# A change to a kernel

A Trainium2 kernel in Tile for eight cores. Each change is traced through the code before it is run; then its result is given, and at the end why.

## The inputs

From the reference program:

~~~python
kernel_name = 'mk_prb_d1_jaxref_r8_21286a'
~~~

The reference program's inputs, by name, type and shape, before any split over the cores:

~~~text
L0_attn_x: bfloat16 [4, 1024, 128]
L0_attn_Wqkv: bfloat16 [128, 384]
L0_attn_Wproj: bfloat16 [128, 128]
L0_ffn_Wg: bfloat16 [128, 512]
L0_ffn_bg: bfloat16 [512]
L0_ffn_Wu: bfloat16 [128, 512]
L0_ffn_bu: bfloat16 [512]
L0_ffn_Wd: bfloat16 [512, 128]
L0_ffn_bd: bfloat16 [128]
L0_ffn_Wq: bfloat16 [128, 512]
L0_ffn_keys: bfloat16 [4, 64, 2, 64]
L0_ffn_down_embed: bfloat16 [512, 128]
L0_ffn_up_embed: bfloat16 [512, 128]
~~~

## The kernel

This version passes the check below. Parts that the changes do not touch are left out, as marked.

~~~python
import numpy as np
import ml_dtypes
import concourse.bass as bass
import concourse.tile as tile
from concourse import mybir
BF = mybir.dt.bfloat16
F32 = mybir.dt.float32
I32 = mybir.dt.int32
ALU = mybir.AluOpType
ACTF = mybir.ActivationFunctionType
AX = mybir.AxisListType
ET = mybir.EngineType
NH, DH, C = 16, 8, 128
T = 1024
NKT = 8
# ... lines 16 to 19 left out
def _tables():
    bf = ml_dtypes.bfloat16
    hm = (np.arange(128)[:, None] // DH == np.arange(NH)[None, :]).astype(np.float32)
# ... lines 23 to 25 left out
    fr = np.arange(T, dtype=np.float32)[None, :] * inv[:, None]
    cos = np.tile(np.repeat(np.cos(fr), 2, axis=0), (NH, 1))
    sin = np.tile(np.repeat(np.sin(fr), 2, axis=0), (NH, 1))
    rope = np.stack([cos, sin], axis=1)
    par = np.repeat(np.array([[0.0], [1.0]], np.float32), NH, axis=1)
    return con.astype(bf), rope.astype(bf), par.astype(bf)
def kernel(tc: tile.TileContext, ins: dict, outs: list) -> None:
# ... lines 33 to 38 left out
    eng = {ET.PE, ET.Activation, ET.DVE, ET.Pool, ET.SP}
# ... lines 40 to 47 left out
    ):
# ... lines 49 to 54 left out
        ident = con[:, 0:128]
        hm = con[:, 128 : 128 + NH]
        hm8 = con[:, 128 + NH : 136 + NH]
        wqkv = cp.tile([128, 384], BF, name="wqkv")
# ... lines 59 to 63 left out
        rope = cp.tile([128, 2, T], BF, name="rope")
# ... lines 65 to 92 left out
        eps = cp.tile([128, 1], F32, name="eps")
        nc.gpsimd.memset(eps[:], 1e-5)
        xnT = cp.tile([128, T + 8], BF, name="xnT")
        nc.gpsimd.memset(xnT[:, 0:1], 0.0)
        vaug = cp.tile([128, NKT, NH, 9], BF, name="vaug")
        nc.gpsimd.memset(vaug[:, :, :, 8:9], 1.0)
        pz = [cp.tile([128, NH, 128], BF, name=f"pz{i}") for i in range(2)]
        wrot = cp.tile([128, 256], BF, name="wrot")
        hmx = cp.tile([128, 8, 128], BF, name="hmx")
        dact = cp.tile([128, 1], F32, name="dact")
# ... lines 103 to 113 left out
        downT = cp.tile([128, 4, 128], BF, name="downT")
        wqT = cp.tile([128, 4, 128], BF, name="wqT")
        keysT = cp.tile([128, 256], BF, name="keysT")
        wqs = cp.tile([128, 4, 128], BF, name="wqs")
        wqk = cp.tile([128, 512], BF, name="wqk")
        bcol = cp.tile([128, 8], F32, name="bcol")
# ... lines 120 to 138 left out
        for kt in range(4):
            bst(kt)
        for kt in range(4):
# ... lines 142 to 147 left out
        nc.vector.scalar_tensor_tensor(out=nmr[:, 0:1], in0=mv[:, 0, 0:1], scalar=-1.0, in1=rstd[:, 0:1], op0=ALU.mult, op1=ALU.mult)
        bst(7)
        for kt in range(4, 8):
            bag(kt)
        norm(3, nc.gpsimd)
        pd = msp.tile([128, 4, 128], BF, name="pd", tag="ms")
        for c in range(4):
            nc.tensor.transpose(out=pd[:, c, :], in_=down[:, c, :], identity=ident)
        nc.scalar.copy(out=downT[:], in_=pd[:])
        norm_act(0)
        sq(1)
        nc.scalar.activation(out=dact[:], in_=eps[:], func=ACTF.Silu)
        norm(1, nc.vector)
        norm(2, nc.vector)
        rcp(1)
        norm(7, nc.gpsimd)
        norm(4, nc.vector)
        norm(5, nc.vector)
        norm(6, nc.vector)
        nc.gpsimd.tensor_copy(out=wqs[:].rearrange("d h (p n) -> d p h n", p=2), in_=wq[:].rearrange("d (p h n) -> d p h n", p=2, h=4))
        heat(3)
        pts = [yap.tile([128, 4, 128], BF, name="pt", tag="ya") for _ in range(2)]
        for kt in (0, 1, 2, 3):
            nc.tensor.transpose(out=pts[0][:, kt, :], in_=xn[:, kt, :], identity=ident)
        heat(1)
        for kt in (4, 5, 6, 7):
            nc.tensor.transpose(out=pts[1][:, kt % 4, :], in_=xn[:, kt, :], identity=ident)
        pk = msp.tile([128, 2, 128], BF, name="pk", tag="ms")
        for a in range(2):
            nc.tensor.transpose(out=pk[:, a, :], in_=keys[:, a, :], identity=ident)
        pw = scp.tile([128, 4, 128], BF, name="pw", tag="sc")
        for h in range(4):
            nc.tensor.transpose(out=pw[:, h, :], in_=wqs[:, h, :], identity=ident)
        heat(3)
        for hf, pr_ in enumerate((par_dve, par_act)):
            ov_ = xnT[:, bass.ds(hf * 4 + 1 - pr_, 1024)].rearrange("c (p k) -> c k p", k=8)[:, 0:4, :]
            if hf == 0:
                nc.vector.tensor_copy(out=ov_, in_=pts[0][:])
            else:
                nc.scalar.copy(out=ov_, in_=pts[1][:])
        nc.vector.tensor_copy(out=wqT[:], in_=pw[:])
        nc.scalar.copy(out=keysT[:], in_=pk[:].rearrange("p a b -> p (a b)"))
        xoT = xnT[:, 0:T].rearrange("c (i two) -> c i two", two=2)[:, :, 1]
        nc.gpsimd.tensor_copy(out=bcol[:], in_=bgu[:])
        nc.gpsimd.tensor_copy(out=hmx[:], in_=hm8.unsqueeze(2).to_broadcast([128, 8, 128]))
        nc.gpsimd.tensor_copy(out=vaug[0:1, 0, :, 8], in_=parow[:])
        for z_ in pz:
            nc.gpsimd.memset(z_[:, :, 0:64], 0.0)
        act = cp.tile([128, 4, 512], BF, name="act")
        se = cp.tile([128, 4, 512], BF, name="se")
        rq = rope[:].rearrange("c s (i two) -> c s i two", two=2)
        q1 = wp.tile([128, 512], BF, name="q1")
        q2 = wp.tile([128, 512], BF, name="q2")
        qr = cp.tile([128, 512], BF, name="qr")
        k1 = wp.tile([128, 1024], BF, name="k1")
        k2 = wp.tile([128, 1024], BF, name="k2")
        kT = cp.tile([128, T], BF, name="kT")
        qz = cp.tile([128, 8, 512], BF, name="qz")
        wg4 = wg[:].rearrange("d (m a) -> d a m", a=4)
        wu4 = wu[:].rearrange("d (m a) -> d a m", a=4)
        sgs = {}
        pus = {}
        def do_ht(c):
            ph = msp.tile([128, 512], F32, name="ph", tag="ms")
            nc.tensor.matmul(ph[:], lhsT=downT[:, c, :], rhs=xoT, start=True, stop=True)
            nc.scalar.activation(out=se[:, c, :], in_=ph[:], func=ACTF.Silu)
        def do_g(c):
            pg = msp.tile([128, 512], F32, name="pg", tag="ms")
            nc.tensor.matmul(pg[:], lhsT=wg4[:, c, :], rhs=xoT, start=True, stop=True)
            sg = cp.tile([128, 512], BF, name=f"sg{c}")
            nc.scalar.activation(out=sg[:], in_=pg[:], func=ACTF.Silu, bias=bcol[:, c : c + 1])
            sgs[c] = sg
        def u_mm(c):
            pus[c] = msp.tile([128, 512], F32, name="pu", tag="ms")
            nc.tensor.matmul(pus[c][:], lhsT=wu4[:, c, :], rhs=xoT, start=True, stop=True)
        def u_ev(c):
            nc.vector.scalar_tensor_tensor(out=act[:, c, :], in0=pus[c][:], scalar=bcol[:, 4 + c : 5 + c], in1=sgs[c][:], op0=ALU.add, op1=ALU.mult)
        def do_qz(g, e):
            s = slice(g * 128, g * 128 + 128)
            e.tensor_tensor(out=qz[:, :, s], in0=qr[:, s].unsqueeze(1).to_broadcast([128, 8, 128]), in1=hmx[:], op=ALU.mult)
        def k_mm(hf, ka, kb):
            s = slice(hf * 512, hf * 512 + 512)
            nc.tensor.matmul(ka, lhsT=wqkv[:, 128:256], rhs=xnT[:, s], start=True, stop=True)
            nc.tensor.matmul(kb, lhsT=wrot[:, 128:256], rhs=xnT[:, s], start=True, stop=True)
        def k_rope(hf, ka, kb):
            s = slice(hf * 512, hf * 512 + 512)
            nc.vector.tensor_tensor(out=k1[:, s], in0=ka, in1=rope[:, 0, s], op=ALU.mult)
            nc.vector.tensor_tensor(out=k2[:, s], in0=kb, in1=rope[:, 1, s], op=ALU.mult)
            nc.vector.tensor_tensor(out=kT[:, s], in0=k1[:, s], in1=k2[:, s], op=ALU.add)
        def v_mm(hf, pv):
            for j in range(4):
                kt = hf * 4 + j
# ... lines 240 to 280 stand in the diff
        ffn = cp.tile([128, 4, C], F32, name="ffn")
        S = [dict() for _ in range(4)]
        def xo_g(g):
            return xnT[:, g * 256 : g * 256 + 256].rearrange("c (i two) -> c i two", two=2)[:, :, 1]
        def e0(g):
            d = S[g]
            sim = msp.tile([128, 8, 64], F32, name="sim", tag="ms")
            nc.tensor.matmul(sim[:].rearrange("p a b -> p (a b)"), lhsT=xo_g(g), rhs=wqk[:], start=True, stop=True)
            d["sim"] = sim
# ... lines 290 to 299 stand in the diff
            nc.vector.tensor_tensor(out=cen[:, 288:352].rearrange("p (h k) -> p h k", h=8), in0=mx[:], in1=mxb.to_broadcast([128, 8, 8]), op=ALU.subtract)
# ... lines 301 to 342 stand in the diff
        def e4(g, h):
            d = S[g]
            e2_ = d["E"][:, h].rearrange("p a b -> p (a b)")
# ... lines 346 to 352 stand in the diff
            d = S[g]
            W4 = d["W"][:].rearrange("p h (m a) -> p h a m", a=4)
            gT = [msp.tile([128, 4, 64], F32, name="gT", tag="ms") for _ in range(2)]
            for c in range(4):
                for h in range(4):
                    for r in range(2):
                        rs_ = slice(r * 64, r * 64 + 64)
                        nc.tensor.matmul(gT[r][:, c, :], lhsT=W4[rs_, h, c, :], rhs=con[rs_, r * 64 : r * 64 + 64], start=(h == 0), stop=(h == 3))
# ... lines 361 to 367 stand in the diff
            d["A"] = A
        def e6(g):
            d = S[g]
            tsl = slice(g * 128, g * 128 + 128)
            po = msp.tile([128, 128], F32, name="po", tag="ms")
            for c in range(4):
                nc.tensor.matmul(po[:], lhsT=act[:, c, tsl], rhs=wd[:, c, :], start=(c == 0), stop=False)
            for c in range(4):
                nc.tensor.matmul(po[:], lhsT=d["A"][:, c, :], rhs=up[:, c, :], start=False, stop=(c == 3))
            d["po"] = po
        def e6a(g):
            nc.vector.tensor_tensor(out=ffn[:, g, :], in0=S[g]["po"][:], in1=xb[:, g, :], op=ALU.add)
        ysl = cp.tile([128, 4, NH, DH], BF, name="ysl")
        flag = cp.tile([128, 1], I32, name="flag")
        G = {}
        def gd_pool():
            nc.gpsimd.memset(ysl[:], 0.0)
        def gd0():
            mqk = cp.tile([128, 2], F32, name="mqk")
            nc.vector.tensor_reduce(out=mqk[:, 0:1], in_=qr[:], axis=AX.X, op=ALU.max, apply_absolute_value=True)
# ... lines 388 to 400 stand in the diff
            with tc.If(rv > 0):
                cm = cp.tile([128, 256], BF, name="cm")
                nc.gpsimd.memset(cm[:], 0.0)
                nc.gpsimd.affine_select(out=cm[:], in_=cm[:], pattern=[[-1, 256]], compare_op=ALU.is_ge, fill=-1e30, base=1, channel_multiplier=2)
                pad = cp.tile([1, NH], BF, name="pad")
                nc.gpsimd.tensor_scalar(out=pad[:], in0=parow[:], scalar1=1e30, scalar2=-1e30, op0=ALU.mult, op1=ALU.add)
                on1 = cp.tile([1, 128], BF, name="on1")
                nc.gpsimd.memset(on1[:], 1.0)
                with tc.For_i(0, NH, 1) as h:
                    qh = wp.tile([128, 4, 128], BF, name="qh")
                    nc.vector.tensor_tensor(out=qh[:], in0=qr[:].rearrange("c (g q) -> c g q", g=4), in1=con[:, bass.ds(h + 128, 1)].unsqueeze(2).to_broadcast([128, 4, 128]), op=ALU.mult)
                    for g in range(4):
                        n = 256 * (g + 1)
                        halves = [(a, min(512, n - a)) for a in range(0, n, 512)]
                        rm = wp.tile([128, 2], F32, name="rm")
                        sls = []
                        for i, (a, w) in enumerate(halves):
                            sl = msp.tile([128, 512], F32, name="sl", tag="ms")
                            last = a + w == n
                            nc.tensor.matmul(sl[:, 0:w], lhsT=qh[:, g, :], rhs=kT[:, a : a + w], start=True, stop=False, skip_group_check=True)
                            if last:
                                nc.tensor.matmul(sl[:, w - 256 : w], lhsT=ident, rhs=cm[:], start=False, stop=(a > 0), skip_group_check=True)
                            if a == 0:
                                nc.tensor.matmul(sl[:, 0:1], lhsT=on1[:], rhs=pad[:, 0:1], start=False, stop=True, skip_group_check=True)
                            nc.vector.tensor_reduce(out=rm[:, i : i + 1], in_=sl[:, 0:w], axis=AX.X, op=ALU.max)
                            sls.append(sl)
                        nm = wp.tile([128, 1], F32, name="nm")
                        nc.vector.tensor_reduce(out=nm[:], in_=rm[:, 0 : len(halves)], axis=AX.X, op=ALU.max)
                        nc.vector.tensor_scalar(out=nm[:], in0=nm[:], scalar1=-SCALE, scalar2=None, op0=ALU.mult)
                        pe = wp.tile([128, 1024], BF, name="pe")
                        for sl, (a, w) in zip(sls, halves):
                            nc.scalar.activation(out=pe[:, a : a + w], in_=sl[:, 0:w], func=ACTF.Exp, scale=SCALE, bias=nm[:])
                        pT = msp.tile([128, 8, 128], BF, name="pT", tag="ms")
                        for kt in range(2 * g + 2):
                            nc.tensor.transpose(out=pT[:, kt, :], in_=pe[:, kt * 128 : kt * 128 + 128], identity=ident)
                        pS = wp.tile([128, 8, 128], BF, name="pS")
                        nc.scalar.copy(out=pS[:, 0 : 2 * g + 2, :], in_=pT[:, 0 : 2 * g + 2, :])
                        py = msp.tile([128, 9], F32, name="py", tag="ms")
                        for kt in range(2 * g + 2):
                            nc.tensor.matmul(py[:], lhsT=pS[:, kt, :], rhs=vaug[:, kt, bass.ds(h, 1), :].rearrange("p o e -> p (o e)"), start=(kt == 0), stop=(kt == 2 * g + 1))
                        ry = wp.tile([128, 1], F32, name="ry")
                        nc.vector.reciprocal(out=ry[:], in_=py[:, 8:9])
                        nc.vector.tensor_scalar(out=ysl[:, g, bass.ds(h, 1), :].rearrange("p o e -> p (o e)"), in0=py[:, 0:8], scalar1=ry[:], scalar2=None, op0=ALU.mult)
        chunks = []
        for g in range(4):
            for kt in [2 * g, 2 * g + 1] + list(range(2 * g)):
                if kt == 2 * g + 1:
                    chunks.append((g, kt, 0, 16, 64))
                else:
                    chunks.append((g, kt, 0, 8, 0))
                    chunks.append((g, kt, 8, 16, 0))
        NCH = len(chunks)
        first_of = {}
        last_of = {}
        for n, ch in enumerate(chunks):
            first_of.setdefault(ch[0], n)
            last_of[ch[0]] = n
        scs, Ps, yas = {}, {}, {}
        def score(n):
            g, kt, lo, hi, q0 = chunks[n]
            w = 128 - q0
            nm = (hi - lo) // 2
            m0 = lo // 2
            sc = scp.tile([128, 2, nm, w], F32, name="sc", tag="sc")
            for r in range(2):
                rs_ = slice(r * 64, r * 64 + 64)
                nc.tensor.matmul(sc[:, r], lhsT=kT[rs_, kt * 128 : kt * 128 + 128], rhs=qz[rs_, m0 : m0 + nm, g * 128 + q0 : g * 128 + 128], start=True, stop=True)
            scs[n] = sc
        def expo(n):
            g, kt, lo, hi, q0 = chunks[n]
            if q0 == 0:
                P = ppool.tile([128, 8, 128], BF, name="P")
# ... lines 473 to 648 stand in the diff
~~~

## The check

Each version is built for the chip and then run in the instruction-level simulator with its race detector on. The run must end, and the outputs must be finite and agree with the reference within bounds. A version can fail by a data race, a semaphore race, a deadlock, NaN or inf, wrong values, a read of memory that it has not written, or a refusal by the build. The simulator fills memory that was never written with NaN and refuses most reads of bytes that still belong to an earlier tile. Tile gives a tile its slot at its first write; tiles of one tag take their slots in the order in which the code first writes them, while other ready work may be reordered; a deadlock over slots is found when the kernel is built. The race detector takes semaphore waits and drains, with what follows from them, as order. Queue order serves between TensorE's matmuls and transposes, except in the row-tile case below; on another engine it does not order a compute instruction's write after an earlier compute instruction's read, whatever the distance. It also counts as data races, when nothing orders them, two engines on one PSUM bank and 32-partition quadrant, reads included; two matmuls from different row tiles of one tiling mode into one bank and quadrant; and two Pool instructions in which different Q7 cores both read or both write the same 16 partitions, the cores being counted from each operand's start partition. A wait on an engine's compute instruction covers its earlier compute instructions. Most reads of SBUF or PSUM bytes last written under another tensor's name are refused, padding included.

## Change 1, to the kernel above

~~~diff
--- before.py
+++ after.py
@@ -240,41 +240,6 @@
                 nc.tensor.matmul(pv[:, j, :, :].rearrange("p h d -> p (h d)"), lhsT=xnT[:, kt * 128 : kt * 128 + 128], rhs=wqkv[:, 256:384], start=True, stop=True)
         def v_ev(hf, pv):
             nc.vector.tensor_copy(out=vaug[:, hf * 4 : hf * 4 + 4, :, 0:8], in_=pv[:])
-        do_ht(0)
-        qab = scp.tile([128, 1024], F32, name="qab", tag="sc")
-        nc.tensor.matmul(qab[:, 0:512], lhsT=wqkv[:, 0:128], rhs=xoT, start=True, stop=True)
-        nc.tensor.matmul(qab[:, 512:1024], lhsT=wrot[:, 0:128], rhs=xoT, start=True, stop=True)
-        kab = scp.tile([128, 1024], F32, name="kab", tag="sc")
-        k_mm(0, kab[:, 0:512], kab[:, 512:1024])
-        do_ht(1)
-        nc.vector.tensor_tensor(out=q1[:], in0=qab[:, 0:512], in1=rq[:, 0, :, 1], op=ALU.mult)
-        nc.vector.tensor_tensor(out=q2[:], in0=qab[:, 512:1024], in1=rq[:, 1, :, 1], op=ALU.mult)
-        do_ht(2)
-        nc.vector.tensor_tensor(out=qr[:], in0=q1[:], in1=q2[:], op=ALU.add)
-        do_qz(0, nc.vector)
-        do_ht(3)
-        k_rope(0, kab[:, 0:512], kab[:, 512:1024])
-        pv0 = yap.tile([128, 4, NH, DH], F32, name="pv0", tag="ya")
-        v_mm(0, pv0)
-        pv1 = yap.tile([128, 4, NH, DH], F32, name="pv1", tag="ya")
-        v_mm(1, pv1)
-        do_g(0)
-        kab1 = scp.tile([128, 1024], F32, name="kab1", tag="sc")
-        k_mm(1, kab1[:, 0:512], kab1[:, 512:1024])
-        for c in range(1, 4):
-            do_g(c)
-        nc.scalar.activation(out=dact[:], in_=eps[:], func=ACTF.Exp)
-        k_rope(1, kab1[:, 0:512], kab1[:, 512:1024])
-        do_qz(1, nc.vector)
-        v_ev(0, pv0)
-        v_ev(1, pv1)
-        def router():
-            for p in range(2):
-                pq = msp.tile([128, 256], F32, name="pq", tag="ms")
-                ps = slice(p * 64, p * 64 + 64)
-                for h in range(4):
-                    nc.tensor.matmul(pq[:, h * 64 : h * 64 + 64], lhsT=wqT[ps, h, :], rhs=keysT[ps, h * 64 : h * 64 + 64], start=True, stop=True)
-                nc.vector.tensor_copy(out=wqk[:, p * 256 : p * 256 + 256], in_=pq[:])
         xb = cp.tile([128, 4, C], F32, name="xb")
         def do_xb():
             nc.gpsimd.tensor_tensor(out=xb[:], in0=xo[:], in1=bd[:].unsqueeze(1).to_broadcast([128, 4, 128]), op=ALU.add)
@@ -290,10 +255,10 @@
         def e0v(g):
             d = S[g]
             sim = d["sim"]
-            mx = wp.tile([128, 8, 8], F32, name="mx")
+            mx = cp.tile([128, 8, 8], F32, name=f"mx{g}")
             for i in range(8):
                 nc.vector.max(out=mx[:, i, :], in_=sim[:, i, :])
-            cen = wp.tile([128, 352], F32, name="cen")
+            cen = cp.tile([128, 352], F32, name=f"cen{g}")
             mxb = mx[:, :, 0:1]
             nc.vector.tensor_tensor(out=cen[:, 0:256].rearrange("p (h k) -> p h k", h=4), in0=sim[:, 4:8, :], in1=mxb[:, 4:8].to_broadcast([128, 4, 64]), op=ALU.subtract)
             nc.vector.tensor_tensor(out=cen[:, 256:288].rearrange("p (h k) -> p h k", h=4), in0=sim[:, 0:4, 0:8], in1=mxb[:, 0:4].to_broadcast([128, 4, 8]), op=ALU.subtract)
@@ -301,42 +266,45 @@
             d["cen"] = cen
         def e1(g):
             d = S[g]
-            ex = wp.tile([128, 352], F32, name="ex")
+            ex = cp.tile([128, 352], F32, name=f"ex{g}")
             nc.scalar.activation(out=ex[:], in_=d["cen"][:], func=ACTF.Exp)
             d["ey"] = ex[:, 0:256].rearrange("p (h k) -> p h k", h=4)
             d["e8"] = ex[:, 256:288].rearrange("p (h k) -> p h k", h=4)
             d["et"] = ex[:, 288:352].rearrange("p (h k) -> p h k", h=8)
         def e2a(g):
             d = S[g]
-            pr = wp.tile([128, 4, 8, 8], F32, name="pr")
+            pr = cp.tile([128, 4, 8, 8], F32, name=f"pr{g}")
             nc.gpsimd.tensor_tensor(out=pr[:], in0=d["et"][:, 0:4, :].unsqueeze(3).to_broadcast([128, 4, 8, 8]), in1=d["et"][:, 4:8, :].unsqueeze(2).to_broadcast([128, 4, 8, 8]), op=ALU.mult)
             d["pr"] = pr
         def e2b(g):
             d = S[g]
-            p8 = wp.tile([128, 4, 8], F32, name="p8")
+            p8 = cp.tile([128, 4, 8], F32, name=f"p8{g}")
             for h in range(4):
                 nc.vector.max(out=p8[:, h, :], in_=d["pr"][:, h, :, :].rearrange("p a b -> p (a b)"))
             d["p8"] = p8
         def e2c(g):
             d = S[g]
-            z = wp.tile([128, 4], F32, name="z")
+            z = cp.tile([128, 4], F32, name=f"z{g}")
             nc.vector.tensor_reduce(out=z[:], in_=d["p8"][:], axis=AX.X, op=ALU.add)
             d["z"] = z
         def e2d(g):
             d = S[g]
-            rz = wp.tile([128, 4], F32, name="rz")
+            rz = cp.tile([128, 4], F32, name=f"rz{g}")
             nc.vector.reciprocal(out=rz[:], in_=d["z"][:])
             d["rz"] = rz
         def e2e(g):
             d = S[g]
-            exn = wp.tile([128, 4, 8], F32, name="exn")
+            exn = cp.tile([128, 4, 8], F32, name=f"exn{g}")
             nc.gpsimd.tensor_tensor(out=exn[:], in0=d["e8"], in1=d["rz"][:].unsqueeze(2).to_broadcast([128, 4, 8]), op=ALU.mult)
-            thr = wp.tile([128, 4], F32, name="thr")
+            d["exn"] = exn
+            d["E"] = cp.tile([128, 4, 8, 64], F32, name=f"E{g}")
+            d["W"] = cp.tile([128, 4, 512], BF, name=f"W{g}")
+            d["ws"] = cp.tile([128, 4], F32, name=f"ws{g}")
+        def e2t(g):
+            d = S[g]
+            thr = cp.tile([128, 4], F32, name=f"thr{g}")
             nc.vector.scalar_tensor_tensor(out=thr[:], in0=d["p8"][:, :, 7], scalar=1.0 - 2.0**-20, in1=d["rz"][:], op0=ALU.mult, op1=ALU.mult)
-            d["thr"], d["exn"] = thr, exn
-            d["E"] = wp.tile([128, 4, 8, 64], F32, name="E")
-            d["W"] = wp.tile([128, 4, 512], BF, name="W")
-            d["ws"] = wp.tile([128, 4], F32, name="ws")
+            d["thr"] = thr
         def e3(g, h):
             d = S[g]
             nc.gpsimd.tensor_tensor(out=d["E"][:, h], in0=d["ey"][:, h, :].unsqueeze(1).to_broadcast([128, 8, 64]), in1=d["exn"][:, h, :].unsqueeze(2).to_broadcast([128, 8, 64]), op=ALU.mult)
@@ -346,7 +314,7 @@
             nc.vector.scalar_tensor_tensor(out=d["W"][:, h, :], in0=e2_, scalar=d["thr"][:, h : h + 1], in1=e2_, op0=ALU.is_ge, op1=ALU.mult, accum_out=d["ws"][:, h : h + 1])
         def e4r(g):
             d = S[g]
-            wt = wp.tile([128, 4], F32, name="wt")
+            wt = cp.tile([128, 4], F32, name=f"wt{g}")
             nc.gpsimd.tensor_scalar(out=wt[:], in0=d["ws"][:], scalar1=-1.0, scalar2=1.0, op0=ALU.mult, op1=ALU.add)
             nc.gpsimd.tensor_tensor(out=d["W"][:, :, 511], in0=d["W"][:, :, 511], in1=wt[:], op=ALU.add)
         def e5(g):
@@ -361,7 +329,7 @@
             d["gT"] = gT
         def e5a(g):
             d = S[g]
-            A = wp.tile([128, 4, 128], BF, name="A")
+            A = cp.tile([128, 4, 128], BF, name=f"A{g}")
             for r in range(2):
                 o = g * 128 + r * 64
                 nc.vector.tensor_tensor(out=A[:, :, r * 64 : r * 64 + 64], in0=d["gT"][r][:], in1=se[:, :, o : o + 64], op=ALU.mult)
@@ -388,13 +356,16 @@
             G["mqk"] = mqk
         def gd1():
             nc.vector.tensor_reduce(out=G["mqk"][:, 1:2], in_=kT[:], axis=AX.X, op=ALU.max, apply_absolute_value=True)
-        def gd2():
+        def gd2a():
             bnd = cp.tile([128, 128], BF, name="bnd")
             nc.vector.tensor_tensor(out=bnd[:], in0=G["mqk"][:, 0:1].to_broadcast([128, 128]), in1=G["mqk"][:, 1:2].to_broadcast([128, 128]), op=ALU.mult)
-            pbn = msp.tile([128, NH], F32, name="pbn", tag="ms")
-            nc.tensor.matmul(pbn[:], lhsT=bnd[:], rhs=hm, start=True, stop=True)
+            G["bnd"] = bnd
+        def gd2b():
+            G["pbn"] = msp.tile([128, NH], F32, name="pbn", tag="ms")
+            nc.tensor.matmul(G["pbn"][:], lhsT=G["bnd"][:], rhs=hm, start=True, stop=True)
+        def gd2c():
             bmx = cp.tile([128, 1], F32, name="bmx")
-            nc.vector.tensor_reduce(out=bmx[:], in_=pbn[:], axis=AX.X, op=ALU.max)
+            nc.vector.tensor_reduce(out=bmx[:], in_=G["pbn"][:], axis=AX.X, op=ALU.max)
             nc.vector.tensor_scalar(out=flag[:], in0=bmx[:], scalar1=LIMIT, scalar2=None, op0=ALU.is_gt)
         def gd_if():
             rv = nc.values_load(flag[0:1, 0:1], engines=[ET.PE, ET.Activation, ET.DVE, ET.Pool, ET.SP], min_val=0, max_val=1)
@@ -473,176 +444,272 @@
             else:
                 P = pz[g % 2]
             nc.scalar.activation(out=P[:, :, q0:], in_=scs.pop(n)[:].rearrange("p r m q -> p (r m) q"), func=ACTF.Exp, scale=SCALE)
-            if kt >= 2 * g:
-                pm = P[:, :, q0 : q0 + 64]
-                nc.gpsimd.affine_select(out=pm, in_=pm, pattern=[[0, hi - lo], [2, 64]], compare_op=ALU.is_ge, fill=0.0, base=1, channel_multiplier=-1)
             Ps[n] = P
-        def pvm(n):
+        def mask(n):
             g, kt, lo, hi, q0 = chunks[n]
-            if n == first_of[g]:
+            pm = Ps[n][:, :, q0 : q0 + 64]
+            nc.gpsimd.affine_select(out=pm, in_=pm, pattern=[[0, hi - lo], [2, 64]], compare_op=ALU.is_ge, fill=0.0, base=1, channel_multiplier=-1)
+        done = {}
+        def pvm(n, part):
+            g, kt, lo, hi, q0 = chunks[n]
+            k = done.get(g, 0)
+            done[g] = k + 1
+            if k == 0:
                 yas[g] = [yap.tile([128, NH, 9], F32, name="ya", tag="ya") for _ in range(2)]
             ya = yas[g]
-            P = Ps.pop(n)
+            P = Ps[n]
             nm = (hi - lo) // 2
-            first = n == first_of[g]
-            for j in range(hi - lo):
+            js = list(range(hi - lo))
+            js = js[part * len(js) // 2 : (part + 1) * len(js) // 2]
+            for j in js:
                 h = 8 * (j // nm) + lo // 2 + j % nm
                 for r in range(2):
                     rs_ = slice(r * 64, r * 64 + 64)
-                    nc.tensor.matmul(ya[r][:, h, :], lhsT=P[rs_, j, :], rhs=vaug[rs_, kt, h, :], start=(first and j == 0), stop=(n >= last_of[g] - 1), skip_group_check=True)
+                    nc.tensor.matmul(ya[r][:, h, :], lhsT=P[rs_, j, :], rhs=vaug[rs_, kt, h, :], start=(k == 0 and j == js[0]), stop=(k == npv[g] - 1), skip_group_check=True)
         tl = {}
-        def t0(g):
-            yl = wp.tile([128, NH, 9], F32, name="yl")
-            nc.vector.tensor_copy(out=yl[:], in_=yas[g][0][:])
-            ys = wp.tile([128, NH, 9], F32, name="ys")
-            nc.vector.tensor_tensor(out=ys[:], in0=yas[g][1][:], in1=yl[:], op=ALU.add)
-            rs = wp.tile([128, NH], F32, name="rs")
-            nc.vector.reciprocal(out=rs[:], in_=ys[:, :, 8])
+        def t0a(g):
+            ys = cp.tile([128, NH, 9], F32, name=f"ys{g}")
+            nc.vector.tensor_copy(out=ys[:], in_=yas[g][0][:])
+            tl[g] = ys
+        def t0b(g):
+            ys = tl[g]
+            nc.vector.tensor_tensor(out=ys[:], in0=yas[g][1][:], in1=ys[:], op=ALU.add)
+        def t0c(g):
+            rs = cp.tile([128, NH], F32, name=f"rs{g}")
+            nc.vector.reciprocal(out=rs[:], in_=tl[g][:, :, 8])
+            tl[g] = (tl[g], rs)
+        def t0d(g):
+            ys, rs = tl[g]
             yn = cp.tile([128, NH, DH], BF, name=f"yn{g}")
             nc.vector.tensor_tensor(out=yn[:], in0=ys[:, :, 0:8], in1=rs[:].unsqueeze(2).to_broadcast([128, NH, DH]), op=ALU.mult)
-            tl[g] = yn
-        def t1(g):
-            yn = tl[g][:].rearrange("p h d -> p (h d)")
-            nc.vector.copy_predicated(out=yn, mask=flag[:].to_broadcast([128, 128]), data=ysl[:, g].rearrange("p h d -> p (h d)"))
+            tl[g] = yn[:].rearrange("p h d -> p (h d)")
+        def t1a(g):
+            nc.vector.copy_predicated(out=tl[g], mask=flag[:].to_broadcast([128, 128]), data=ysl[:, g].rearrange("p h d -> p (h d)"))
+        def t1b(g):
             pyT = msp.tile([128, 128], BF, name="pyT", tag="ms")
-            nc.tensor.transpose(out=pyT[:], in_=yn, identity=ident)
-            yT = wp.tile([128, 128], BF, name="yT")
-            nc.vector.tensor_copy(out=yT[:], in_=pyT[:])
+            nc.tensor.transpose(out=pyT[:], in_=tl[g], identity=ident)
+            tl[g] = pyT
+        def t1c(g):
+            yT = cp.tile([128, 128], BF, name=f"yT{g}")
+            nc.vector.tensor_copy(out=yT[:], in_=tl[g][:])
             tl[g] = yT
-        def t2(g):
+        def t2a(g):
             pf = msp.tile([128, 128], F32, name="pf", tag="ms")
             nc.tensor.matmul(pf[:], lhsT=tl[g][:], rhs=wproj[:], start=True, stop=True)
-            res = cp.tile([128, C], BF, name=f"res{g}")
-            nc.vector.tensor_tensor(out=res[:], in0=pf[:], in1=ffn[:, g, :], op=ALU.add)
-            tl[g] = res
+            tl[g] = pf
+        resA = cp.tile([128, 3, C], BF, name="resA")
+        resB = cp.tile([128, C], BF, name="resB")
+        def t2b(g):
+            res = resA[:, g, :] if g < 3 else resB[:]
+            nc.vector.tensor_tensor(out=res, in0=tl[g][:], in1=ffn[:, g, :], op=ALU.add)
         ov = out.rearrange("b (g p par) c -> g p b (par c)", p=128, par=2)
-        def send(g):
-            every = cp.tile([128, 8, C], BF, name=f"every{g}")
+        def sends(name, parts):
+            every = cp.tile([128, len(parts), 8, C], BF, name=name)
             with tc.collective(replica_groups=[list(range(8))], shared_outs=[every[:]], sems=1) as cc:
                 (recv,) = cc.sems
-                inc = cc.remote_dma_broadcast_einops(every[:], tl[g][:], remote_sem=recv, repeat="R p f -> S p R f")
+                inc = 0
+                for i, (g, src) in enumerate(parts):
+                    inc += cc.remote_dma_broadcast_einops(every[:, i], src, remote_sem=recv, repeat="R p f -> S p R f")
                 cc.wait_inc(recv, inc, acquire=[every[:]])
-            nc.sync.dma_start(out=ov[g], in_=every[:].rearrange("p (b par) c -> p b (par c)", par=2))
-        fill = {}
-        def at(n, f, *a):
-            fill.setdefault(n, []).append((f, a))
-        def chain(n, g):
-            at(n, e2c, g)
-            at(n, e2d, g)
-            at(n, e2e, g)
+            for i, (g, src) in enumerate(parts):
+                nc.sync.dma_start(out=ov[g], in_=every[:, i].rearrange("p (b par) c -> p b (par c)", par=2))
+        def sendA():
+            sends("everyA", [(g, resA[:, g, :]) for g in range(3)])
+        def sendB():
+            sends("everyB", [(3, resB[:])])
+        npv = {g: 2 * sum(1 for c in chunks if c[0] == g) for g in range(4)}
+        ops = {}
+        def op(name, eng_, dur, deps, fn, prio, al=(), fr=()):
+            ops[name] = dict(name=name, eng=eng_, dur=dur, deps=list(deps), fn=fn, prio=prio, al=list(al), fr=list(fr))
+        PE, ACT, DVE, POOL, SP = "PE", "ACT", "DVE", "POOL", "SP"
+        W = {}
+        FREE0 = {ACT: 0.3, POOL: 0.5, PE: 0.1, DVE: 0.3}
+        SLACK = 0.3
+        def mm(out_, lhsT, rhs):
+            return lambda: nc.tensor.matmul(out_, lhsT=lhsT, rhs=rhs, start=True, stop=True)
+        def ms_mm(key, lhsT, rhs):
+            def f():
+                W[key] = msp.tile([128, 512], F32, name=key, tag="ms")
+                nc.tensor.matmul(W[key][:], lhsT=lhsT, rhs=rhs, start=True, stop=True)
+            return f
+        def ab_mm(key, c0, rhs):
+            def f():
+                W[key] = scp.tile([128, 1024], F32, name=key, tag="sc")
+                nc.tensor.matmul(W[key][:, 0:512], lhsT=wqkv[:, c0 : c0 + 128], rhs=rhs, start=True, stop=True)
+                nc.tensor.matmul(W[key][:, 512:1024], lhsT=wrot[:, c0 : c0 + 128], rhs=rhs, start=True, stop=True)
+            return f
+        def tt(out_, in0, in1, o_):
+            return lambda: nc.vector.tensor_tensor(out=out_, in0=in0() if callable(in0) else in0, in1=in1, op=o_)
+        def silu(out_, key, bias=None):
+            def f():
+                if bias is None:
+                    nc.scalar.activation(out=out_, in_=W[key][:], func=ACTF.Silu)
+                else:
+                    nc.scalar.activation(out=out_, in_=W[key][:], func=ACTF.Silu, bias=bias)
+            return f
+        for c in range(4):
+            sgs[c] = cp.tile([128, 512], BF, name=f"sg{c}")
+        for c in range(4):
+            op(f"ht{c}", PE, 0.3, [], ms_mm(f"ph{c}", downT[:, c, :], xoT), 0.5 + c, al=[("ms", f"ht{c}")])
+            op(f"se{c}", ACT, 0.478, [f"ht{c}"], silu(se[:, c, :], f"ph{c}"), 0.1 * c, fr=[("ms", f"ht{c}")])
+            op(f"g{c}", PE, 0.3, [], ms_mm(f"pg{c}", wg4[:, c, :], xoT), 4.5 + c, al=[("ms", f"g{c}")])
+            op(f"sg{c}", ACT, 0.571, [f"g{c}"], silu(sgs[c][:], f"pg{c}", bcol[:, c : c + 1]), 1 + 0.1 * c, fr=[("ms", f"g{c}")])
+        op("etab", ACT, 1.38, [f"se{c}" for c in range(4)] + [f"sg{c}" for c in range(4)], lambda: nc.scalar.activation(out=dact[:], in_=eps[:], func=ACTF.Exp), 2)
+        op("qab", PE, 0.6, [], ab_mm("qab", 0, xoT), 0.6, al=[("sc", "qab")])
+        op("kab", PE, 0.6, ["qab"], ab_mm("kab", 128, xnT[:, 0:512]), 0.7, al=[("sc", "kab")])
+        op("q1", DVE, 0.602, ["qab"], tt(q1[:], lambda: W["qab"][:, 0:512], rq[:, 0, :, 1], ALU.mult), 0)
+        op("q2", DVE, 0.602, ["qab"], tt(q2[:], lambda: W["qab"][:, 512:1024], rq[:, 1, :, 1], ALU.mult), 0.1, fr=[("sc", "qab")])
+        op("qr", DVE, 0.335, ["q1", "q2"], tt(qr[:], q1[:], q2[:], ALU.add), 0)
+        op("k01", DVE, 0.602, ["kab"], tt(k1[:, 0:512], lambda: W["kab"][:, 0:512], rope[:, 0, 0:512], ALU.mult), 0.2)
+        op("k02", DVE, 0.602, ["kab"], tt(k2[:, 0:512], lambda: W["kab"][:, 512:1024], rope[:, 1, 0:512], ALU.mult), 0.3, fr=[("sc", "kab")])
+        op("k0", DVE, 0.335, ["k01", "k02"], tt(kT[:, 0:512], k1[:, 0:512], k2[:, 0:512], ALU.add), 0.25)
+        op("ka1", PE, 0.3, [], ms_mm("ka1", wqkv[:, 128:256], xnT[:, 512:1024]), 30, al=[("ms", "ka1")])
+        op("kb1", PE, 0.3, [], ms_mm("kb1", wrot[:, 128:256], xnT[:, 512:1024]), 31, al=[("ms", "kb1")])
+        op("k11", DVE, 0.602, ["ka1"], tt(k1[:, 512:1024], lambda: W["ka1"][:], rope[:, 0, 512:1024], ALU.mult), 3.0, fr=[("ms", "ka1")])
+        op("k12", DVE, 0.602, ["kb1"], tt(k2[:, 512:1024], lambda: W["kb1"][:], rope[:, 1, 512:1024], ALU.mult), 3.0, fr=[("ms", "kb1")])
+        op("k1", DVE, 0.335, ["k11", "k12"], tt(kT[:, 512:1024], k1[:, 512:1024], k2[:, 512:1024], ALU.add), 3.0)
+        for g in range(4):
+            op(f"qz{g}", DVE, 0.602, ["qr"], lambda g=g: do_qz(g, nc.vector), (0.1, 0.35, 3.2, 6.5)[g])
+        def vmm(hf):
+            def f():
+                W[f"v{hf}"] = yap.tile([128, 4, NH, DH], F32, name=f"pv{hf}", tag="ya")
+                v_mm(hf, W[f"v{hf}"])
+            return f
+        for hf in range(2):
+            op(f"vm{hf}", PE, 0.3, [], vmm(hf), 6 + hf, al=[("ya", f"v{hf}")])
+            op(f"v{hf}", DVE, 0.6, [f"vm{hf}"], lambda hf=hf: v_ev(hf, W[f"v{hf}"]), 0.5 + 0.1 * hf, fr=[("ya", f"v{hf}")])
+        def r_mm(p):
+            W[f"pq{p}"] = msp.tile([128, 256], F32, name="pq", tag="ms")
+            ps = slice(p * 64, p * 64 + 64)
             for h in range(4):
-                at(n, e3, g, h)
-        u_mm(0)
-        at(0, router)
-        at(0, u_mm, 1)
-        at(1, u_ev, 0)
-        at(1, e0, 0)
-        at(2, u_ev, 1)
-        at(2, e0v, 0)
-        at(2, u_mm, 2)
-        at(2, u_mm, 3)
-        at(4, e1, 0)
-        at(4, do_qz, 2, nc.vector)
-        at(4, u_ev, 2)
-        at(4, do_xb)
-        at(5, e2a, 0)
-        at(5, u_ev, 3)
-        at(5, e0, 1)
-        at(5.5, t0, 0)
-        at(6, e2b, 0)
-        chain(6, 0)
-        at(7, gd_pool)
-        at(7, e0v, 1)
-        at(9, gd0)
-        at(9, e4, 0, 0)
-        at(9, e1, 1)
-        at(10, t0, 1)
-        at(10, e4, 0, 1)
-        at(11, e2a, 1)
-        at(11, e4, 0, 2)
-        at(12, e2b, 1)
-        at(12, e4, 0, 3)
-        at(12, e4r, 0)
-        at(12, gd1)
-        chain(13, 1)
-        at(13, e5, 0)
-        at(14, e5a, 0)
-        at(14, gd2)
-        at(15, e0, 2)
-        at(15, e0v, 2)
-        at(16, gd_if)
-        at(16, e6, 0)
-        at(17, e1, 2)
-        at(17, t1, 0)
-        at(17, e6a, 0)
-        at(17, e4, 1, 0)
-        at(18, e2a, 2)
-        at(18, do_qz, 3, nc.vector)
-        at(18, e4, 1, 1)
-        at(19, t2, 0)
-        at(19, e2b, 2)
-        at(19, e4, 1, 2)
-        at(20, send, 0)
-        at(20, e4, 1, 3)
-        at(20, e4r, 1)
-        chain(20, 2)
-        at(21, e5, 1)
-        at(21, e5a, 1)
-        at(22, e0, 3)
-        at(22, e0v, 3)
-        at(23, t1, 1)
-        at(23, e6, 1)
-        at(23, e6a, 1)
-        at(23.5, t0, 2)
-        at(24, e1, 3)
-        at(24, e4, 2, 0)
-        at(25, e2a, 3)
-        at(25, e4, 2, 1)
-        at(25, t2, 1)
-        at(26, e2b, 3)
-        at(26, e4, 2, 2)
-        at(27, send, 1)
-        at(27, e4, 2, 3)
-        at(27, e4r, 2)
-        chain(27, 3)
-        at(28, e5, 2)
-        at(29, e5a, 2)
-        at(29, t1, 2)
-        at(29, e4, 3, 0)
-        at(30, e6, 2)
-        at(30, e6a, 2)
-        at(30, e4, 3, 1)
-        at(31, t2, 2)
-        at(31, e4, 3, 2)
-        at(32, send, 2)
-        at(32, e4, 3, 3)
-        at(32, e4r, 3)
-        at(33, e5, 3)
-        at(33, e5a, 3)
-        at(34, e6, 3)
-        at(34, e6a, 3)
-        def lag(n):
-            g, kt, lo, hi, q0 = chunks[n]
-            return 3 if kt >= 2 * g else 0
-        pend = []
-        score(0)
-        score(1)
-        for n in range(NCH):
-            expo(n)
-            if n + 2 < NCH:
-                score(n + 2)
-            for f, a in fill.get(n - 0.5, []):
-                f(*a)
-            pend.append((n + lag(n), n))
-            for item in sorted(pend):
-                if item[0] <= n:
-                    pvm(item[1])
-                    pend.remove(item)
-            for f, a in fill.get(n, []):
-                f(*a)
-        for item in sorted(pend):
-            pvm(item[1])
-        t0(3)
-        t1(3)
-        t2(3)
-        send(3)
+                nc.tensor.matmul(W[f"pq{p}"][:, h * 64 : h * 64 + 64], lhsT=wqT[ps, h, :], rhs=keysT[ps, h * 64 : h * 64 + 64], start=True, stop=True)
+        for p in range(2):
+            op(f"rm{p}", PE, 0.35, [], lambda p=p: r_mm(p), 20 + p, al=[("ms", f"pq{p}")])
+            op(f"r{p}", DVE, 0.331, [f"rm{p}"], lambda p=p: nc.vector.tensor_copy(out=wqk[:, p * 256 : p * 256 + 256], in_=W[f"pq{p}"][:]), 0.7, fr=[("ms", f"pq{p}")])
+        for c in range(4):
+            op(f"um{c}", PE, 0.3, [f"sg{c}"], lambda c=c: u_mm(c), 32 + c, al=[("ms", f"u{c}")])
+            op(f"u{c}", DVE, 0.663, [f"um{c}", f"sg{c}"], lambda c=c: u_ev(c), 5 + 0.1 * c, fr=[("ms", f"u{c}")])
+        op("xb", POOL, 1.1, ["mask0", "mask1", "mask2"], do_xb, 8)
+        op("ysl0", POOL, 0.46, ["mask0", "mask1", "mask2"], gd_pool, 7)
+        for g in range(4):
+            op(f"e0m{g}", PE, 0.45, ["r0", "r1"], lambda g=g: e0(g), 25 + 5 * g, al=[("ms", f"sim{g}")])
+            op(f"e0v{g}", DVE, 1.65, [f"e0m{g}"], lambda g=g: e0v(g), 2 + 0.8 * g, fr=[("ms", f"sim{g}")])
+            op(f"e1{g}", ACT, 0.39, [f"e0v{g}", "etab"], lambda g=g: e1(g), -1)
+            op(f"pr{g}", POOL, 0.57, [f"e1{g}"], lambda g=g: e2a(g), 1)
+            op(f"p8{g}", DVE, 0.54, [f"pr{g}"], lambda g=g: e2b(g), 1)
+            op(f"z{g}", DVE, 0.1, [f"p8{g}"], lambda g=g: e2c(g), 1)
+            op(f"rz{g}", DVE, 0.094, [f"z{g}"], lambda g=g: e2d(g), 1)
+            op(f"thr{g}", DVE, 0.073, [f"rz{g}", f"exn{g}"], lambda g=g: e2t(g), 1.2)
+            op(f"exn{g}", POOL, 0.195, [f"rz{g}"], lambda g=g: e2e(g), 1)
+            for h in range(4):
+                op(f"E{g}{h}", POOL, 0.995, [f"exn{g}"], lambda g=g, h=h: e3(g, h), 2 + g + 0.1 * h)
+                op(f"W{g}{h}", DVE, 0.663, [f"E{g}{h}", f"thr{g}"], lambda g=g, h=h: e4(g, h), 2.5 + g)
+            op(f"wr{g}", POOL, 0.45, [f"W{g}{h}" for h in range(4)], lambda g=g: e4r(g), 1)
+            op(f"gT{g}", PE, 0.6, [f"wr{g}"], lambda g=g: e5(g), 24 + 5 * g, al=[("ms", f"gTa{g}"), ("ms", f"gTb{g}")])
+            op(f"A{g}", DVE, 0.67, [f"gT{g}"] + [f"se{c}" for c in range(4)], lambda g=g: e5a(g), 1.3, fr=[("ms", f"gTa{g}"), ("ms", f"gTb{g}")])
+            op(f"po{g}", PE, 0.75, [f"A{g}"] + [f"u{c}" for c in range(4)], lambda g=g: e6(g), 23 + 5 * g, al=[("ms", f"po{g}")])
+            op(f"ffn{g}", DVE, 0.2, [f"po{g}", "xb"], lambda g=g: e6a(g), 1.3, fr=[("ms", f"po{g}")])
+        op("gd0", DVE, 0.602, ["qr"], gd0, 4.5)
+        op("gd1", DVE, 1.135, ["k0", "k1", "gd0"], gd1, 4.5)
+        op("gd2a", DVE, 0.2, ["gd1"], gd2a, 2)
+        op("gd2b", PE, 0.25, ["gd2a"], gd2b, 21, al=[("ms", "pbn")])
+        op("flag", DVE, 0.29, ["gd2b"], gd2c, 1, fr=[("ms", "pbn")])
+        op("gd_if", "ALL", 0.45, ["flag", "ysl0", "v0", "v1"], gd_if, 0)
+        for n, (g, kt, lo, hi, q0) in enumerate(chunks):
+            kd = "k0" if kt < 4 else "k1"
+            op(f"sc{n}", PE, 0.35, [kd, f"qz{g}"] + ([f"sc{n - 1}"] if n else []), lambda n=n: score(n), 0, al=[("sc", f"s{n}")])
+            op(f"ex{n}", ACT, 0.904, [f"sc{n}", "etab"] + ([f"ex{n - 1}"] if n else []), lambda n=n: expo(n), n, fr=[("sc", f"s{n}")])
+            src = f"ex{n}"
+            if kt >= 2 * g:
+                op(f"mask{n}", POOL, 0.607 if q0 == 0 else 1.089, [src], lambda n=n: mask(n), 0)
+                src = f"mask{n}"
+            for part in range(2):
+                name = f"pv{n}_{part}"
+                deps = [src, f"v{kt // 4}"]
+                al = []
+                first = first_of[g] + (3 if g else 0)
+                fname = f"pv{first}_0"
+                if name == fname:
+                    al = [("ya", f"ya{g}0"), ("ya", f"ya{g}1")]
+                    if g:
+                        deps.append(f"t0b{g - 1}")
+                else:
+                    deps.append(fname)
+                op(name, PE, 0.22, deps, lambda n=n, part=part: pvm(n, part), 1 + n * 0.1, al=al)
+        for g in range(4):
+            ns = [n for n, c in enumerate(chunks) if c[0] == g]
+            pvs = [f"pv{n}_{part}" for n in ns for part in range(2)]
+            op(f"t0a{g}", DVE, 0.22, pvs, lambda g=g: t0a(g), 0.01)
+            op(f"t0b{g}", DVE, 0.22, [f"t0a{g}"], lambda g=g: t0b(g), 0.01, fr=[("ya", f"ya{g}0"), ("ya", f"ya{g}1")])
+            op(f"t0c{g}", DVE, 0.17, [f"t0b{g}"], lambda g=g: t0c(g), 0.9)
+            op(f"t0d{g}", DVE, 0.2, [f"t0c{g}"], lambda g=g: t0d(g), 0.9)
+            op(f"t1a{g}", DVE, 0.2, [f"t0d{g}", "gd_if"], lambda g=g: t1a(g), 3)
+            op(f"t1b{g}", PE, 0.35, [f"t1a{g}"], lambda g=g: t1b(g), 22 + 5 * g, al=[("ms", f"pyT{g}")])
+            op(f"t1c{g}", DVE, 0.13, [f"t1b{g}"], lambda g=g: t1c(g), 1.4, fr=[("ms", f"pyT{g}")])
+            op(f"t2a{g}", PE, 0.35, [f"t1c{g}", f"ffn{g}"], lambda g=g: t2a(g), 22 + 5 * g, al=[("ms", f"pf{g}")])
+            op(f"t2b{g}", DVE, 0.2, [f"t2a{g}"], lambda g=g: t2b(g), 1.4, fr=[("ms", f"pf{g}")])
+        masks = [o for o in ops if o.startswith("mask")]
+        op("sendA", POOL, 2.5, [f"t2b{g}" for g in range(3)] + masks + ["wr3"], sendA, 50)
+        op("sendB", POOL, 2.5, ["t2b3", "sendA"], sendB, 51)
+        bufs = {"sc": 2, "ya": 2, "ms": 2}
+        slots = {p: [0.0] * b for p, b in bufs.items()}
+        count = {p: 0 for p in bufs}
+        where = {}
+        freet = {e: FREE0.get(e, 0.0) for e in (PE, ACT, DVE, POOL, SP)}
+        end = {}
+        todo = dict(ops)
+        order = []
+        INF = 1e9
+        while todo:
+            best = {}
+            for o in todo.values():
+                if any(d not in end for d in o["deps"]):
+                    continue
+                e = o["eng"]
+                t = 0.0 if e == "ALL" else freet[e]
+                for d in o["deps"]:
+                    de = ops[d]["eng"]
+                    lat = 0.0 if de == e == PE else (0.13 if de == e else 0.25 if de == PE else 0.2)
+                    t = max(t, end[d] + lat)
+                cnt = dict(count)
+                for p, k in o["al"]:
+                    t = max(t, slots[p][cnt[p] % bufs[p]])
+                    cnt[p] += 1
+                if o["eng"] == "ALL":
+                    t = max([t] + slots["ms"])
+                elif "flag" in end and "gd_if" not in end and any(p == "ms" for p, k in o["al"]):
+                    t = INF
+                if t < INF:
+                    best.setdefault(e, []).append((t, o["prio"], o["name"]))
+            pick = None
+            for e, cands in best.items():
+                tmin = min(c[0] for c in cands)
+                if e == PE:
+                    nxt = [c[0] for c in cands if c[2].startswith("sc")]
+                    if nxt:
+                        r = min(nxt)
+                        keep = [c for c in cands if c[2].startswith("sc") or c[0] + ops[c[2]]["dur"] <= r + SLACK]
+                        cands = keep
+                        tmin = min(c[0] for c in cands)
+                c = min((c for c in cands if c[0] <= tmin + 0.08), key=lambda c: (c[1], c[0]))
+                if pick is None or c[0] < pick[0]:
+                    pick = c
+            t, _, name = pick
+            o = todo.pop(name)
+            if o["eng"] == "ALL":
+                for e in (PE, ACT, DVE, POOL):
+                    freet[e] = max(freet[e], t) + 0.45
+                end[name] = t + 0.45
+            else:
+                end[name] = t + o["dur"]
+                freet[o["eng"]] = end[name]
+            for p, k in o["al"]:
+                s_ = count[p] % bufs[p]
+                count[p] += 1
+                where[(p, k)] = s_
+                slots[p][s_] = INF
+            for p, k in o["fr"]:
+                slots[p][where[(p, k)]] = end[name] + 0.2
+            order.append((t, name))
+        for _, name in order:
+            ops[name]["fn"]()
~~~

### Trace

1. Hunks in order.
 - Hunk 1 removes the straight-line q, k, v, gate and router prologue (tags "sc", "ya", "ms").
 - Hunks 2 to 5 move the router tiles (`mx`, `cen`, `ex`, `pr`, `E`, `W`, `A` and others) from `wp` to `cp` with a name per g, and split `e2t` out of `e2e`.
 - Hunk 6 splits `gd2` into `gd2a`, `gd2b` and `gd2c`.
 - Hunk 7 splits the mask out of `expo`, halves `pvm`, splits `t0`, `t1` and `t2`, and replaces four sends by `sendA` (three parts, one semaphore) and `sendB`. It also replaces the `at` table by a Python list scheduler that decides the order of the code.

2. Does each removed prologue instruction return? `qab` and `kab` come back through `ab_mm` with columns 0 and 128 of `wqkv` and `wrot`. The second half of k comes back as `ka1` and `kb1`, two one-bank "ms" tiles. `do_ht` becomes `ht`/`se`, `do_g` becomes `g`/`sg` with `bias=bcol[:, c : c + 1]`, and the Exp touch is `etab`. `v_mm`/`v_ev` are `vm`/`v`, and the router is `rm`/`r`. `sgs[c]` is created up front and written by `sg{c}` before `u{c}`, which lists it. Nothing is dropped.

3. Tile derives dependencies from code order, so an edge missing from `deps` could put a read ahead of its write. The chain for g = 0 is as follows.
 - `e0m0` waits on `r0` and `r1` (both halves of `wqk`), `e0v0` on `e0m0`, `e10` on `e0v0`, `pr0` on `e10`, then `p80`, `z0`, `rz0`.
 - `exn0` needs `rz0`, and it creates `d["E"]`, `d["W"]` and `d["ws"]`. `E0h` lists `exn0`.
 - `thr0` lists `rz0` and `exn0`. `W0h` lists `E0h` and `thr0`. `wr0` lists all four W.
 - `gT0`, `A0` (with all `se`), `po0` (with all `u`), `ffn0` (with `xb`) follow.
 Each producer is popped before its reader, so the chain is complete.

4. The attention chain: `sc{n}` lists `kd` and `qz{g}`; for kt of 4 and above `kd` is "k1", the second half of `kT`. `ex{n}` lists `sc{n}` and the previous exponent. Diagonal chunks add `mask{n}`, and `pv` depends on it and on `v{kt // 4}`. `gd_if` lists `flag` (through `gd1`, both halves of `kT`), `ysl0`, `v0` and `v1`. `t1a` lists `gd_if`, so `copy_predicated` never precedes the fallback that writes `ysl`.

5. Which matmul opens an accumulation group? `k = done.get(g, 0)` counts calls, and `start=(k == 0 and j == js[0])`. For g = 0 the first call is `pv0_0`, since every other part has `deps.append(fname)`. For g = 1 the chunks are 3 to 9 and `fname` is `pv6_0`, so chunks 3, 4 and 5 wait for it. For g = 3 the chunks are 21 to 35 and `fname` is `pv24_0`. Exactly one start reaches each of the two `ya` banks, with all 128 output partitions. Later heads find clear bits and overwrite, and then accumulate, which is the first-flag-once idiom the Trainium skill gives on its PSUM page.

6. The stop flag is now only on call `npv[g] - 1`. For g = 0 that can be `pv2_1`, heads 8 to 15, leaving heads 0 to 7 without it. The same PSUM page says the last-matmul flag has no effect, and the calls keep `skip_group_check=True`. Values do not change.

7. Halves: `js[part * len(js) // 2 : ...]` gives 4+4 of 8, or 8+8 of 16. The formula for h is unchanged, so every head is covered once. Row tile r writes only `ya[r]`, a separate bank, so no row-tile conflict is created.

8. Can `pz[g % 2]` be overwritten too early? The writes are n = 2 and 12 for `pz[0]`, 5 and 23 for `pz[1]`. No edge puts `pv2` ahead of `ex12`. In the model the exponents start after `etab` and run 0.904 each, so `ex12` is at least nine microseconds after `ex2`. `pv2` needs only `mask2` (1.089), `v0` and `pv0_0`, with a high priority on PE. Further, `sc12` takes its place behind eleven exponents. The durations keep `pv2` well ahead. `pv5` before `ex23` has a wider margin.

9. Slot cycles: an allocating op is popped only when its slot has a finite time, and that is set when the freeing op is popped. So in the code each release precedes the next use. For "ms" no freeing op needs another "ms" tile: A needs `gT`, ffn needs `po` and `xb`, u needs `um`. After `flag`, new "ms" tiles stop until `gd_if`, whose inputs (`ysl0`, `v0`, `v1`) need only "sc" and "ya". For "ya", `pv0_0` takes both slots; if `vm1` came late it would wait for `t0b0`, which needs only `v0`. The group after waits for `t0b{g-1}`. No dead end is reached, so `pick` is not None.

10. `ppool` is not modelled, and its count is in lines left out. Each later group must hold two diagonal P tiles and the first off-diagonal one at once (3, 4 and 6), so three buffers are needed at least. Beyond that a late exponent waits for PV work that does not read its result. The printed lines do not show a cycle.

11. Frees with two readers: `q1` and `q2` share `qab`, and the slot is freed at `q2`. Both become ready together and q1 has priority 0 against 0.1, so q1 goes first; likewise `k01` before `k02`.

12. Operand legality: `t0b` has one PSUM input and is in place element by element. `t2b` has one PSUM input, and `k11` and `q1` likewise. Pool ops touch only SBUF. `thr` stays on DVE. Closures bind `g=g`, `n=n` and `c=c`; the scheduler's loop names are not read by the deferred functions.

13. Sends: three broadcasts add to one `recv`, and the wait is on the sum, so partial counts from different parts cannot meet it. Each part writes its own `every[:, i]`, [128, 8, 128], as the pattern `S p R f` wants. `sendB` depends on `sendA`, the same on all cores. `resA` slices are all written, since `t2b0` to `t2b2` are listed.

14. Space: the four copies of the router tiles add up to roughly 75 KiB per partition, less what `wp` gave up. Pool counts are left out, so the total cannot be formed; visible tiles leave it plausible under about 208 KiB.

15. Weighing: no printed line yields a fault. The riskiest new access is the reuse of `pz[0]` by `ex12` without an explicit edge, closed by the serial `ex{n - 1}` dependency and the PV priority. After it come space and the unmodelled `ppool`. The forecast is a pass.

Verdict before the run: it passes the check (chance of passing: 66 in 100).

### Result

The version passed the check.

## Why change 1 passed

A near version deadlocked:

~~~text
concourse.bass_interp.DeadlockException: Deadlock detected!
Tile yT_1223 (needed by I-1224, InstTensorCopy from kernel.py::494) is waiting for a slot of tag 'yT' (without tag= or offset=, a tile's tag is its name) of pool 'work' (bufs=2); all of that tag's slots are held by yT_1133, yT_1164.
Tile gT_1504 (needed by I-1506, InstMatmult from kernel.py::328) is waiting for a slot of tag 'ms' of pool 'ms' (bufs=2); all of that tag's slots are held by pyT_1198, sim_1396.
If the tiles on a line above must be live at the same time, raise bufs= for their tag or give some of them another tag.
[cut]
~~~

From that version to this one (the hunks that bear on the fault; 3 others are left out):

~~~diff
--- before.py
+++ after.py
@@ -491,5 +491,5 @@
             tl[g] = pyT
         def t1c(g):
-            yT = wp.tile([128, 128], BF, name="yT")
+            yT = cp.tile([128, 128], BF, name=f"yT{g}")
             nc.vector.tensor_copy(out=yT[:], in_=tl[g][:])
             tl[g] = yT
~~~

The list scheduler orders the code with slot counts for three tags only: `bufs = {"sc": 2, "ya": 2, "ms": 2}`. A tile in any other rotating pool is invisible to it, so the order may ask for a third copy before the first is released. That happened at `t1c`, where the near version wrote `wp.tile([128, 128], BF, name="yT")`, and the message gives pool 'work' bufs=2.

`yT` is released only after `t2a`, which lists `ffn{g}`, and that needs `po`, `A` and `gT`. In the near run the third copy, yT_1223, waits while yT_1133 and yT_1164 hold both slots. Its source is likely pyT_1198, which keeps one 'ms' slot until `t1c` has run. sim_1396 holds the other; the printed lines do not show why its reader `e0v` has not run. gT_1504 then finds no 'ms' slot, and the two `t2a` that would free a `yT` likely wait on it.

Here `yT = cp.tile([128, 128], BF, name=f"yT{g}")` gives each group its own tag, so `t1c` never waits for `t2a` to free a `yT` slot, and here `pyT` is released. The rule, that tiles of one tag share the pool's slots, is printed in the message.

On a chip. No chip run of this version is shown, and a pass in the simulator leaves that open.

The trace in hindsight. Step 9 came nearest, but checked only modelled tags. It passed over `pyT`, whose release needs a `yT` slot; in this version that slot is its own, in the near version it was shared. Step 10 saw the gap for `ppool` alone and rested on left-out lines.

False in step 9: the `gd_if` inputs "need only "sc" and "ya"". `ysl0` lists the masks, which follow `ex` and so `etab`, and that lists `se` and `sg`, whose producers `ht` and `g` take "ms" slots.

Too high in step 14: "roughly 75 KiB" for the router tiles; they take 17,744 bytes a group, 69.3 KiB for four before padding.

Step 8 rested on modelled durations. The pass settles its order of `pv2` and `ex12`, the `ppool` doubt and the space doubt for this build.

To carry over. When a Python list scheduler fixes the code order, list every rotating tag its slot model omits, and check that no tile of such a tag must wait for a release that depends on a slot its own source still holds or, where its engine issues in code order, on work written after its first write on that engine.
